# A change to a kernel

A Trainium2 kernel in raw Bass. Each change is traced through the code before it is run; then its result is given, and at the end why.

## The inputs

From the reference program:

~~~python
kernel_name = 'mk_gnn_resnorm_d4_gnn_r32_5c7e2c'
~~~

The reference program's inputs, by name, type and shape:

~~~text
x: float32 [3125, 96]
src: int32 [103125]
dst: int32 [103125]
edge_attr_96: float32 [103125, 96]
edge_weight: float32 [103125]
L0_gnn_weight: float32 [96, 96]
L0_gnn_bias: float32 [96]
L1_gnn_W1: float32 [96, 96]
L1_gnn_b1: float32 [96]
L1_gnn_W2: float32 [96, 96]
L1_gnn_b2: float32 [96]
L1_gnn_W3: float32 [96, 96]
L1_gnn_b3: float32 [96]
L2_gnn_W1: float32 [96, 96]
L2_gnn_b1: float32 [96]
L2_gnn_W2: float32 [96, 96]
L2_gnn_b2: float32 [96]
L2_gnn_gn1_w: float32 [96]
L2_gnn_gn1_b: float32 [96]
L2_gnn_gn1_a: float32 [96]
L2_gnn_gn2_w: float32 [96]
L2_gnn_gn2_b: float32 [96]
L2_gnn_gn2_a: float32 [96]
L3_gnn_Wq: float32 [96, 96]
L3_gnn_bq: float32 [96]
L3_gnn_Wk: float32 [96, 96]
L3_gnn_bk: float32 [96]
L3_gnn_We: float32 [96, 96]
L3_gnn_be: float32 [96]
L3_gnn_Wv: float32 [96, 96]
L3_gnn_bv: float32 [96]
~~~

## The kernel

This version passes the check below. Parts that the changes do not touch are left out, as marked.

~~~python
from contextlib import ExitStack
import numpy as np
import concourse.bass as bass
from concourse import mybir
F32 = mybir.dt.float32
BF16 = mybir.dt.bfloat16
I32 = mybir.dt.int32
ALU = mybir.AluOpType
ACT = mybir.ActivationFunctionType
AX = mybir.AxisListType
P = 128
HALF_P = P // 2
N = 3125
D = 96
# ... lines 15 to 17 left out
NT = -(-N // P)
NPAD = NT * P
LAST = N - (NT - 1) * P
COLS = 3136
# ... lines 22 to 25 left out
PB = 5
G = 8
NG = -(-E // (P * G))
ET = NG * G
# ... lines 30 to 67 left out
    def sem(self, name):
        self.sems.append(self.nc.alloc_semaphore(f"{self.name}_{name}"))
        return self.sems[-1]
# ... lines 71 to 90 left out
def build_adjacency(nc, key, dst_i, w_cols, src_flat, dst_flat, key_dram, dstf_dram, adj):
    ctx = ExitStack()
    with ctx:
        mem = Phase(nc, ctx, "build_adjacency")
        zero = mem.sb("zero", [P, COLS])
        w = mem.sb("w", [P, ET])
        rest = mem.sb("rest", [P, ET])
# ... lines 98 to 106 left out
        before = mem.sb("before", [P, P], BF16)
# ... lines 108 to 160 left out
        def _(pool):
# ... lines 162 to 168 left out
            def scatter(g, s, first=False):
                pool.wait_ge(pay_ready, g + 1)
                if not first:
# ... lines 172 to 212 left out
        def _(dve):
# ... lines 214 to 216 left out
            nc.vector.tensor_copy(rest[:], dst_i[:])
            dve.drain()
            nc.vector.scalar_tensor_tensor(key[:], key[:], float(COLS), rest[:], ALU.mult, ALU.add)
# ... lines 220 to 229 left out
            nc.vector.tensor_tensor(key_off[:].rearrange("p (g k) -> p g k", k=G),
                                    key[:].rearrange("p (g k) -> p g k", k=G),
                                    dump[:].unsqueeze(1).broadcast_to((P, NG, G)), ALU.subtract)
            nc.vector.tensor_tensor(rest[:], w[:], wv[:, :, 2], ALU.subtract)
            dve.drain()
            nc.vector.tensor_copy(wv[:, :, 3], rest[:])
            dve.drain()
            nc.vector.tensor_tensor(w[:], rest[:], wv[:, :, 3], ALU.subtract)
# ... lines 238 to 240 left out
            def compare(g, s, use, first=False):
                dve.wait_ge(row_landed[s], 16 * (use + 1))
                if not first:
# ... lines 244 to 252 left out
            def finish(g, s, first=False):
                dve.wait_ge(sums_ready, g + 1)
                if not first:
# ... lines 256 to 275 left out
def layer_norm_stats(nc, dve, act_mem, x, mean, sd, var_ready, sd_ready, n):
# ... lines 277 to 281 left out
    nc.vector.tensor_tensor(dif[:], st[:, :, 1], st[:, :, 4], ALU.subtract)
# ... lines 283 to 292 left out
def layer_norm(nc, dve, act_mem, x, out, mean, sd, var_ready, sd_ready, n):
    layer_norm_stats(nc, dve, act_mem, x, mean, sd, var_ready, sd_ready, n)
    for t in range(NT):
        last = nc.vector.tensor_scalar(out[:, t, :], x[:, t, :], mean[:, t:t + 1], sd[:, t:t + 1], ALU.subtract, ALU.mult)
    return last
def first_pass(nc, x_nm, adj, adj_count, adj_weight, x, agg):
    ctx = ExitStack()
    with ctx:
        mem = Phase(nc, ctx, "first_pass")
# ... lines 302 to 308 left out
        acc = mem.ps("acc", [P, NB * BANK])
# ... lines 310 to 345 left out
        def _(act):
            def split(t, s, use, first=False):
                act.wait_ge(pair_landed[s], 16 * (use + 1))
                if not first:
# ... lines 350 to 361 left out
            nc.scalar.copy(agg[0:D + 2, 0:HALF], acc[0:D + 2, 0:HALF])
        @block.tensor
        def _(pe):
            def multiply(t, s, first=False, ends=False):
# ... lines 366 to 368 left out
                for lo, hi in BLOCKS:
                    nc.tensor.matmul(acc[0:D + 2, lo:hi], lhs[s][:], count[:, s, lo:hi], start=first, stop=False)
# ... lines 371 to 380 left out
        def _(dve):
# ... lines 382 to 387 left out
            def scale(t, s, use, first=False):
                dve.wait_ge(pair_landed[s], 16 * (use + 1))
                if not first:
# ... lines 391 to 410 left out
def add_edges(nc, key, dst_f, ring_col, in_reach, parts, hi_f, strip, x_lanes, ident, ci, x, w_blocks, c_blocks, last_stored):
    ctx = ExitStack()
    with ctx:
        mem = Phase(nc, ctx, "add_edges")
# ... lines 415 to 555 left out
        def _(pe):
# ... lines 557 to 559 left out
            def spots(g):
                why = "the first node of the place of a tile in the reach of its four, cut off at its end"
# ... lines 562 to 592 left out
        def _(dve):
            nc.vector.tensor_scalar(hi_f[:], hi_f[:], 12582912.0, None, ALU.subtract).then_inc(hi_f_ready, 1)
            nc.vector.tensor_tensor(parts[:, 2, :], parts[:, 2, :], parts[:, 3, :].bitcast(BF16)[:, 0:ET], ALU.subtract).then_inc(rest_ready, 1)
# ... lines 596 to 615 left out
            def places(g, s, half):
                n, m = PLACES // 2, G // 2
                table = place2[:, bass.ds(g * G + half * m, m), :].unsqueeze(2).broadcast_to((P, m, n, 2))
                row = place_of[:].rearrange("p (a two) -> p a two", two=2).unsqueeze(1).broadcast_to((P, m, n, 2))
                nc.vector.tensor_tensor(pairs(hot[s][:, half * m:(half + 1) * m, :], n), row, table, ALU.is_equal).then_inc(hot_ready, 1)
# ... lines 621 to 695 left out
            nc.vector.tensor_tensor(third2[:], parts[:, 2, :].unsqueeze(2).broadcast_to((P, ET, 2)),
                                    piece[:].unsqueeze(2).broadcast_to((P, ET, 2)), ALU.subtract)
# ... lines 698 to 712 left out
def graph_layers(nc, w_blocks, c_blocks, weights, rows, columns, kvq_w, kvq_b, kv_dram, q3_dram, ident, ci, x, eps, last_stored):
# ... lines 714 to 717 left out
    CHUNKS = NT // PB
    D3 = 3 * D
    ctx = ExitStack()
    with ctx:
        mem = Phase(nc, ctx, "graph_layers")
# ... lines 723 to 733 left out
        g3 = mem.sb("g3", [P, NT, D3], BF16)
        crow = mem.sb("crow", [NT, NT, LANES], BF16)
        rest = [mem.sb(f"rest{s}", [P, PB, D]) for s in range(2)]
        wkvq = mem.sb("wkvq", [D + 1, D3])
        none = mem.sb("none", [P, 2 * D])
        none_b = mem.sb("none_b", [P, QPARTS * D], BF16)
        wsb = [mem.sb(f"w{k}", [D + (k == 0), D]) for k in range(PASSES)]
        bias_row = [None] + [mem.sb(f"b{k}", [P, D]) for k in range(1, 4)]
        cols = mem.sb("cols", [D, 8])
        one_b = mem.sb("one_b", [NT, 1], BF16)
        one_f = mem.sb("one_f", [NT, 1])
        no_in = mem.sb("no_in", [P, NT])
        cj = mem.sb("cj", [P, NT])
        dis = mem.sb("dis", [P, NT])
        pos = mem.sb("pos", [P, NT])
        st = mem.sb("st", [P, 6])
        mv = mem.sb("mv", [P, 2])
        sd = mem.sb("sd", [P, 1])
        gmv = mem.sb("gmv", [D, 2])
        gs = mem.sb("gs", [D, 8])
        st5 = mem.sb("st5", [P, PB, 6])
        mean5 = mem.sb("mean5", [P, PB])
        dif5 = mem.sb("dif5", [P, PB])
        var5 = mem.sb("var5", [P, PB])
        sd5 = mem.sb("sd5", [P, PB])
        shift5 = mem.sb("shift5", [P, PB])
        y5 = [mem.sb(f"y5_{s}", [P, PB, D]) for s in range(2)]
        acc = [mem.ps(f"acc{s}", [P, BANK]) for s in range(2)]
# ... lines 762 to 767 stand in the diff
        consts_ready = mem.sem("consts_ready")
        w_landed = [mem.sem(f"w_landed{s}") for s in range(W_SLOTS)]
        c_landed = [mem.sem(f"c_landed{s}") for s in range(C_SLOTS)]
        rest_ready = mem.sem("rest_ready")
        piece_ready = mem.sem("piece_ready")
        g3_ready = mem.sem("g3_ready")
        g_ready = mem.sem("g_ready")
        in_ps = mem.sem("in_ps")
        w_deg_ps = mem.sem("w_deg_ps")
        cj_max = mem.sem("cj_max")
        cj_sqrt = mem.sem("cj_sqrt")
        dis_max = mem.sem("dis_max")
        dis_sqrt = mem.sem("dis_sqrt")
        dis_ready = mem.sem("dis_ready")
        acc_done = mem.sem("acc_done")
        sums_read = mem.sem("sums_read")
        h_ready = mem.sem("h_ready")
        h_turned = mem.sem("h_turned")
        agg_ready = mem.sem("agg_ready")
        prod_done = mem.sem("prod_done")
        prod_read = mem.sem("prod_read")
        prod_copied = mem.sem("prod_copied")
        var_ready = mem.sem("var_ready")
        sd_ready = mem.sem("sd_ready")
        x_ready = mem.sem("x_ready")
        no_msg_ready = mem.sem("no_msg_ready")
        x_turned = mem.sem("x_turned")
        feat_ready = mem.sem("feat_ready")
        gvar_ready = mem.sem("gvar_ready")
        gsd_ready = mem.sem("gsd_ready")
        gscale_ready = mem.sem("gscale_ready")
        relu_ready = mem.sem("relu_ready")
        hT_ready = mem.sem("hT_ready")
        hT_turned = mem.sem("hT_turned")
        turn_read = mem.sem("turn_read")
        var5_ready = mem.sem("var5_ready")
        sd5_ready = mem.sem("sd5_ready")
# ... lines 805 to 812 stand in the diff
        none_ready = mem.sem("none_ready")
        q_high = mem.sem("q_high")
        q_rest = mem.sem("q_rest")
        q_middle = mem.sem("q_middle")
        q3_ready = mem.sem("q3_ready")
        tables_stored = mem.sem("tables_stored")
        mem.sems.append(last_stored)
        block = ctx.enter_context(nc.Block())
        L = LANES
        xT = w_tab[3][:].rearrange("p t c -> p (t c)")
        def kvq(c):
            at = (c % 2) * PB * D3
            return w_tab[c // 2][0:L].rearrange("p t c -> p (t c)")[:, at:at + PB * D3].rearrange("p (j d) -> p j d", d=D3)
        def count_job(j):
            return j // NT not in WEIGHTED
        def w_index(j):
            return j - NT
        def c_index(j):
            return j if j < NT else j - 3 * NT
        def chunk(c):
            return slice(PB * c, PB * (c + 1))
        def nodes(b):
            return slice(L * b, L * (b + 1))
        @block.sync
        def _(sp):
            c_rows = c_blocks[:, L + 1, :].rearrange("b (t c) -> t b c", c=P)[:, :, 0:L]
            def load(j):
                if count_job(j):
                    n, s = c_index(j), c_index(j) % C_SLOTS
                    if n >= C_SLOTS:
                        before = n - C_SLOTS if n - C_SLOTS < NT else n - C_SLOTS + 3 * NT
                        sp.wait_ge(acc_done, before + 1)
# ... lines 845 to 849 left out
                    sp.dma_start(w_tab[s][:].rearrange("p t c -> p (t c)"), w_blocks[j % NT]).then_inc(w_landed[s], 16)
            load(0)
            sp.dma_start(crow[:, 0:NT - 1, :], c_rows[:, 0:NT - 1, :]).then_inc(crow_loaded, 16)
            load(1)
            for k in range(PASSES):
                sp.dma_start(wsb[k][0:D], weights[k]).then_inc(loaded, 16)
            sp.dma_start(wsb[0][D:D + 1], rows[0].unsqueeze(0)).then_inc(loaded, 16)
            for k in range(1, 4):
                sp.dma_start(bias_row[k][:], rows[k].partition_broadcast(P)).then_inc(loaded, 16)
            for k in range(8):
                sp.dma_start(cols[:, k:k + 1], columns[k].unsqueeze(1)).then_inc(loaded, 16)
            sp.dma_start(wkvq[0:D, :], kvq_w).then_inc(loaded, 16)
            sp.dma_start(wkvq[D:D + 1, :], kvq_b).then_inc(loaded, 16)
            sp.wait_ge(last_stored, 32)
            sp.dma_start(crow[:, NT - 1, :], c_rows[:, NT - 1, :]).then_inc(crow_loaded, 16)
            sp.dma_start(wrow[:], w_blocks[:, L + 1, :].rearrange("b (t c) -> t b c", c=L)).then_inc(wrow_loaded, 16)
            for j in range(2, JOBS):
                load(j)
            sp.wait_ge(none_ready, 2)
            sp.dma_start(kv_dram[N:NPAD, :], none[0:NPAD - N, :]).then_inc(tables_stored, 16)
            sp.dma_start(q3_dram[N:N + P, :], none_b[:]).then_inc(tables_stored, 16)
            for c in range(CHUNKS):
                hi = PB * (c + 1)
                sp.wait_ge(kvq_read[0], (hi + 1) // 2)
                sp.wait_ge(kvq_read[1], hi // 2)
                area = slice(PB * L * c, PB * L * (c + 1))
                sp.dma_start(kv_dram[area, :].rearrange("(t p) c -> p t c", p=L), kvq(c)[:, :, 0:2 * D]).then_inc(tables_stored, 16)
                sp.wait_ge(q3_ready, c + 1)
                sp.dma_start(q3_dram[area, :].rearrange("(t p) c -> p t c", p=L), g3[0:L, chunk(c), :]).then_inc(tables_stored, 16)
# ... lines 879 to 885 stand in the diff
                whole, left = kvq(c)[:, :, 2 * D:D3], rest[0][0:L]
                if c > 0:
                    pool.wait_ge(q3_ready, c)
                nc.gpsimd.tensor_copy(g3[0:L, chunk(c), 0:D], whole).then_inc(q_high, 1)
                pool.wait_ge(q_high, c + 1)
                nc.gpsimd.tensor_tensor(left, whole, g3[0:L, chunk(c), 0:D], ALU.subtract).then_inc(q_rest, 1)
                pool.wait_ge(q_rest, c + 1)
                nc.gpsimd.tensor_copy(g3[0:L, chunk(c), D:2 * D], left).then_inc(q_middle, 1)
                pool.wait_ge(q_middle, c + 1)
                nc.gpsimd.tensor_tensor(g3[0:L, chunk(c), 2 * D:D3], left, g3[0:L, chunk(c), D:2 * D], ALU.subtract).then_inc(q3_ready, 1)
        @block.scalar
        def _(act):
            def split(n, source):
                nc.scalar.copy(g3[0:L, chunk(n % CHUNKS), 0:D], source).then_inc(piece_ready, 1)
            def split_on(n):
                act.wait_ge(rest_ready, n + 1)
                nc.scalar.copy(g3[0:L, chunk(n % CHUNKS), D:2 * D], rest[n % 2][0:L]).then_inc(piece_ready, 1)
            for n in range(CHUNKS):
                act.wait_ge(hT_ready, n + 1)
                split(n, y5[n % 2][0:L])
                split_on(n)
            act.wait_ge(cj_max, 1)
            nc.scalar.activation(cj[:], cj[:], ACT.Sqrt).then_inc(cj_sqrt, 1)
            def own_rows(b):
                nc.scalar.activation(no_msg[b % 2][0:L], x[0:L, b, :], ACT.Copy, scale=no_in[0:L, b:b + 1]).then_inc(no_msg_ready, 1)
            own_rows(0)
            def deviation(b):
                act.wait_ge(var_ready, b + 1)
                nc.scalar.activation(sd[:], mv[:, 1:2], ACT.Sqrt, bias=eps[:, 0:1]).then_inc(sd_ready, 1)
            def first_g(b):
                act.wait_ge(x_ready, b + 1)
                if b == 0:
                    act.wait_ge(dis_ready, 1)
                nc.scalar.activation(g[0][0:L, b, :], x[0:L, b, :], ACT.Copy, scale=dis[0:L, b:b + 1]).then_inc(g_ready, 1)
            def out_copies(c):
# ... lines 921 to 931 stand in the diff
                    if j < NT - 1:
                        own_rows(j + 1)
                    if k in WEIGHTED:
                        act.wait_ge(acc_done, j + 1)
                        nc.scalar.copy(aggT[j % 2][0:D], acc[j % 2][0:D, 0:L]).then_inc(agg_ready, 1)
                    else:
                        act.wait_ge(h_turned, c_index(j) + 1)
                        nc.scalar.copy(aggT[j % 2][0:D], turn[j % 2][0:D, 0:L]).then_inc(agg_ready, 1)
                    if k == 0:
                        if b > 0:
                            deviation(b - 1)
                        if b == 2:
                            act.wait_ge(dis_max, 1)
                            nc.scalar.activation(dis[:], dis[:], ACT.Sqrt).then_inc(dis_sqrt, 1)
                        if b > 2:
                            first_g(b - 3)
                        if b == NT - 1:
                            deviation(b)
                            for late in range(b - 2, NT):
                                first_g(late)
                    elif k == 3:
                        act.wait_ge(var_ready, NT + b + 1)
                        nc.scalar.activation(sd[:], mv[:, 1:2], ACT.Sqrt, bias=eps[:, 0:1]).then_inc(sd_ready, 1)
                        act.wait_ge(x_turned, b + 1)
                        nc.scalar.copy(feat[1][:, nodes(b)], turn[j % 2][0:D, 0:L]).then_inc(feat_ready, 1)
                    elif k > 3:
                        act.wait_ge(prod_done, j + 1)
                        nc.scalar.copy(feat[k % 2][:, nodes(b)], prod[j % 2][0:D, 0:L]).then_inc(prod_copied, 1)
                if k > 3:
                    i = k - 4
                    act.wait_ge(gvar_ready, i + 1)
                    nc.scalar.activation(gs[:, 1:2], gs[:, 0:1], ACT.Sqrt, bias=eps[0:D, 1:2]).then_inc(gsd_ready, 1)
                    act.wait_ge(gscale_ready, i + 1)
                    def relu(c):
                        area = slice(c * PB * L, (c + 1) * PB * L)
# ... lines 967 to 982 stand in the diff
                            for u in range(PB):
                                done = nc.scalar.activation(x[0:L, PB * c + u, :], y5[c % 2][0:L, u, :], ACT.Identity,
                                                            bias=shift5[0:L, u:u + 1], scale=sd5[0:L, u:u + 1])
# ... lines 986 to 992 stand in the diff
            def turned(j):
                if count_job(j):
                    pe.wait_ge(h_ready, c_index(j) + 1)
                    if 4 * NT <= j < 4 * NT + 2:
                        pe.wait_ge(feat_ready, NT - 1 + j % NT)
                    nc.tensor.transpose(turn[j % 2][0:D, 0:L], h[j % 2][0:L, :], ident[0:L, 0:L]).then_inc(h_turned, 1)
            def product(j):
                k, b = divmod(j, NT)
                if j == 0:
                    pe.wait_ge(loaded, 16 * (PASSES + 4 + 8 + 2))
                pe.wait_ge(agg_ready, j + 1)
                if j >= 2:
                    if (j - 2) // NT > 3:
                        pe.wait_ge(prod_copied, j - 2 - 4 * NT + 1)
                    else:
                        pe.wait_ge(prod_read, j - 2 + 1)
                out = prod[j % 2]
                if k > 3:
                    nc.tensor.matmul(out[0:D, 0:L], wsb[k][:], aggT[j % 2][0:D], start=True, stop=True).then_inc(prod_done, 1)
                else:
                    rows_in = D + (k == 0)
                    nc.tensor.matmul(out[0:L, 0:D], aggT[j % 2][0:rows_in], wsb[k][:], start=True, stop=True).then_inc(prod_done, 1)
            def x_turn(j):
                if j // NT == 3:
# ... lines 1017 to 1021 left out
            def main(j, t):
# ... lines 1023 to 1033 left out
                if b == 0:
                    if k == 0 and t % PB == 0:
                        pe.wait_ge(g3_ready, t // PB + 1)
                    if k == 4:
                        pe.wait_ge(g3_ready, CHUNKS + t + 1)
                    if k == 5 and t % PB == 0:
                        pe.wait_ge(g3_ready, CHUNKS + NT + t // PB + 1)
                return nc.tensor.matmul(acc[j % 2][:, 0:D3], c_tab[s][0:L, t, :], g3[0:L, t, :], start=t == 0, stop=t == NT - 1)
            pe.wait_ge(consts_ready, 1)
            for j in range(JOBS):
# ... lines 1044 to 1049 left out
                for t in range(NT):
# ... lines 1051 to 1053 left out
                    if j == 0 and t == NT - 1:
                        pe.wait_ge(crow_loaded, 32)
                        for i in range(NT):
                            row = nc.tensor.matmul(deg[0][0:L, i:i + 1], crow[:, i, :], one_b[:], start=True, stop=True)
                        row.then_inc(in_ps, 1)
                    if j == 2 and t == 3:
                        pe.wait_ge(wrow_loaded, 16)
                        for i in range(NT):
                            row = nc.tensor.matmul(deg[1][0:L, i:i + 1], wrow[:, i, :], one_f[:], start=True, stop=True)
                        row.then_inc(w_deg_ps, 1)
                    at = (8, 16) if count_job(j) else (6, 10)
                    fresh = b == 0 and k in (4, 5)
                    if j >= 1 and not (b == 0 and k == 5):
                        if t == at[0] and count_job(j - 1):
                            turned(j - 1)
                        if t == at[1 if count_job(j - 1) else 0]:
                            product(j - 1)
                        if t == 21:
                            x_turn(j - 1)
                if b == NT - 1 and k > 3:
                    turned(j)
                    product(j)
                    def half(c):
                        pe.wait_ge(hT_ready, CHUNKS * (k - 3) + c + 1)
                        if c >= 2 and k == 4:
                            pe.wait_ge(rest_ready, CHUNKS + c - 1)
                        if c >= 2 and k == 5:
                            pe.wait_ge(turn_read, c - 1)
                        for u in range(PB):
                            t = PB * c + u
                            last = nc.tensor.transpose(turn[c % 2][0:L, u * D:(u + 1) * D], feat[k % 2][:, nodes(t)], ident[0:D, 0:D])
# ... lines 1085 to 1116 stand in the diff
                return a[0:L, b:b + 1]
            def spread(a, c):
                return a[0:L, chunk(c)].unsqueeze(2).broadcast_to((L, PB, D))
            def split(n, source):
                dve.wait_ge(piece_ready, 2 * n + 1)
                nc.vector.tensor_tensor(rest[n % 2][0:L], source, g3[0:L, chunk(n % CHUNKS), 0:D], ALU.subtract).then_inc(rest_ready, 1)
            def split_on(n):
                dve.wait_ge(piece_ready, 2 * n + 2)
                nc.vector.tensor_tensor(g3[0:L, chunk(n % CHUNKS), 2 * D:D3], rest[n % 2][0:L], g3[0:L, chunk(n % CHUNKS), D:2 * D],
                                        ALU.subtract).then_inc(g3_ready, 1)
                dve.drain()
            nc.vector.memset(none[:], 0.0).then_inc(none_ready, 1)
            nc.vector.memset(none_b[:], 0.0).then_inc(none_ready, 1)
            for s in range(2):
                nc.vector.memset(aggT[s][D:D + 1, :], 1.0)
            nc.vector.memset(one_b[:], 1.0)
            nc.vector.memset(one_f[:], 1.0)
            dve.drain()
            dve.sem_inc(consts_ready, 1)
            def scaled(c):
                nc.vector.tensor_tensor(y5[c % 2][0:L], x[0:L, chunk(c), :], spread(ci, c), ALU.mult).then_inc(hT_ready, 1)
            scaled(0)
            for c in range(CHUNKS):
                dve.drain()
                if c + 1 < CHUNKS:
# ... lines 1142 to 1145 left out
            split_on(CHUNKS - 1)
            dve.wait_ge(in_ps, 1)
            dve.wait_ge(last_stored, 32)
            nc.vector.tensor_scalar(pos[0:L], deg[0][0:L, 0:NT], 0.0, None, ALU.is_gt)
            nc.vector.tensor_scalar(no_in[0:L], deg[0][0:L, 0:NT], 0.0, None, ALU.is_le)
            nc.vector.memset(cj[:], 1.0)
            dve.drain()
            nc.vector.tensor_scalar(cj[0:L], deg[0][0:L, 0:NT], 1.0, None, ALU.max)
# ... lines 1154 to 1160 left out
            def sums(j):
# ... lines 1162 to 1165 left out
                pieces = acc[j % 2][0:L, 0:D3].rearrange("p (k c) -> p c k", k=3)
# ... lines 1167 to 1175 left out
            def normalise(j, n):
# ... lines 1177 to 1186 left out
                nc.vector.tensor_scalar(x[0:L, b, :], a[0:L], mv[0:L, 0:1], sd[0:L], ALU.subtract, ALU.mult).then_inc(x_ready, 1)
            def finish(j):
                k, b = divmod(j, NT)
                dve.wait_ge(prod_done, j + 1)
                out = prod[j % 2][0:L, 0:D]
# ... lines 1192 to 1205 left out
                nc.vector.tensor_copy(g3[0:L, b, 0:D], x[0:L, b, :])
                dve.drain()
                nc.vector.tensor_tensor(z[0:L], x[0:L, b, :], g3[0:L, b, 0:D], ALU.subtract)
                dve.drain()
                nc.vector.tensor_copy(g3[0:L, b, D:2 * D], z[0:L])
                dve.drain()
                nc.vector.tensor_tensor(g3[0:L, b, 2 * D:D3], z[0:L], g3[0:L, b, D:2 * D], ALU.subtract).then_inc(g3_ready, 1)
            def degrees():
                dve.wait_ge(w_deg_ps, 1)
                nc.vector.tensor_scalar(dis[0:L], deg[1][0:L, 0:NT], 1.0, None, ALU.add)
# ... lines 1216 to 1229 left out
            def scales(i):
# ... lines 1231 to 1238 left out
                nc.vector.tensor_tensor(gs[:, 7:8], gs[:, 5:6], gs[:, 6:7], ALU.subtract)
                dve.drain()
                nc.vector.tensor_tensor(gs[:, 7:8], gs[:, 7:8], gs[:, 7:8], ALU.mult)
                dve.drain()
                nc.vector.tensor_tensor(gs[:, 0:1], gs[:, 7:8], gmv[:, 1:2], ALU.add).then_inc(gvar_ready, 1)
                dve.wait_ge(gsd_ready, i + 1)
                nc.vector.reciprocal(gs[:, 2:3], gs[:, 1:2])
                dve.drain()
                nc.vector.tensor_tensor(gs[:, 3:4], gs[:, 2:3], gw, ALU.mult)
                nc.vector.tensor_tensor(gs[:, 4:5], b, gs[:, 6:7], ALU.subtract)
                dve.drain()
                nc.vector.tensor_tensor(gs[:, 4:5], gs[:, 4:5], gs[:, 3:4], ALU.mult)
                dve.drain()
                nc.vector.tensor_tensor(gs[:, 4:5], gs[:, 4:5], gb, ALU.add).then_inc(gscale_ready, 1)
            def residual(i, c):
                area = slice(c * PB * L, (c + 1) * PB * L)
                dve.wait_ge(relu_ready, CHUNKS * i + c + 1)
                mine, other = feat[i % 2], feat[1 - i % 2]
                nc.vector.tensor_tensor(mine[:, area], mine[:, area], other[:, area], ALU.add).then_inc(hT_ready, 1)
            def rows_of(c):
                return turn[c % 2][0:L, 0:PB * D].rearrange("p (j d) -> p j d", d=D)
            def layer_out(c):
                a = y5[c % 2]
                dve.wait_ge(hT_turned, CHUNKS + c + 1)
                nc.vector.tensor_tensor(a[0:L], rows_of(c), x[0:L, chunk(c), :], ALU.add).then_inc(turn_read, 1)
# ... lines 1264 to 1271 stand in the diff
                nc.vector.tensor_tensor(var5[0:L], st5[0:L, :, 2], st5[0:L, :, 5], ALU.add)
                dve.drain()
                nc.vector.tensor_tensor(dif5[0:L], dif5[0:L], dif5[0:L], ALU.mult)
# ... lines 1275 to 1295 stand in the diff
            dve.drain()
            sums(0)
            for j in range(1, NT):
                sums(j)
                finish(j - 1)
                dve.drain()
                if j == 2:
                    degrees()
            finish(NT - 1)
            for j in range(NT, 4 * NT):
                finish(j)
                dve.drain()
            for i in range(2):
                first = (4 + i) * NT
                sums(first)
# ... lines 1311 to 1325 stand in the diff
                            split_on(CHUNKS + c - 1)
                    else:
# ... lines 1328 to 1335 stand in the diff
        mem = Phase(nc, ctx, "first_layer_out")
        xT = mem.sb("xT", [D, NPAD])
        xw = mem.sb("xw", [P, NT, D])
        w0 = mem.sb("w0", [D, D])
        bias = mem.sb("bias0", [P, D])
        degs = mem.sb("degs", [P, NT, 2])
        loop = mem.sb("loop", [P, NT, P])
        has_in = mem.sb("has_in", [P, NT])
        no_in = mem.sb("no_in", [P, NT])
        cj = mem.sb("cj", [P, NT])
        stats = (mem.sb("st", [P, NT, 6]), mem.sb("dif", [P, NT]), mem.sb("var", [P, NT]))
        mean = mem.sb("mean", [P, NT])
        sd = mem.sb("sd", [P, NT])
        acc = mem.ps("acc", [P, NB * BANK])
        small = mem.ps("small", [P, NT, 2])
        loaded = mem.sem("loaded")
        set_up = mem.sem("set_up")
        loop_landed = mem.sem("loop_landed")
        loop_ready = mem.sem("loop_ready")
        loop_stored = mem.sem("loop_stored")
        xT_ps = mem.sem("xT_ps")
        xT_ready = mem.sem("xT_ready")
        xw_ps = mem.sem("xw_ps")
        xw_ready = mem.sem("xw_ready")
# ... lines 1360 to 1367 left out
        def _(sp):
# ... lines 1369 to 1371 left out
            whole = blocks[:, 0:P * COLS].rearrange("t (p c) -> p t c", p=P)[:, :, 0:P]
            rest = adj_weight[N - LAST:N, N - LAST:N]
            sp.dma_start(loop[:, 0:NT - 1, :], whole).then_inc(loop_landed, 16)
            sp.dma_start(loop[0:LAST, NT - 1, 0:LAST], rest).then_inc(loop_landed, 16)
            sp.wait_ge(loop_ready, 1)
            sp.dma_start(whole, loop[:, 0:NT - 1, :]).then_inc(loop_stored, 16)
            sp.dma_start(rest, loop[0:LAST, NT - 1, 0:LAST]).then_inc(loop_stored, 16)
            sp.wait_ge(loop_stored, 32)
        @block.scalar
        def _(act):
            act.wait_ge(xT_ps, 1)
            nc.scalar.copy(xT[:], acc[0:D, 0:NPAD]).then_inc(xT_ready, 1)
# ... lines 1384 to 1388 left out
        def _(pe):
# ... lines 1390 to 1398 left out
            pe.wait_ge(xT_ready, 1)
            for t in range(NT):
                at = node_cols(t)
                last = nc.tensor.matmul(acc[:, at:at + D], xT[:, t * P:(t + 1) * P], w0[:], start=True, stop=True)
# ... lines 1403 to 1441 left out
def convolutions(nc, adj_count, adj_weight, weights, rows, columns, ident, x, w_deg, eps):
# ... lines 1443 to 1446 left out
    with ctx:
        mem = Phase(nc, ctx, "convolutions")
# ... lines 1449 to 1452 left out
        xT = mem.sb("xT2", [D, NPAD])
# ... lines 1454 to 1466 left out
        acc = mem.ps("acc2", [P, NB * BANK])
# ... lines 1468 to 1510 left out
        def _(act):
            act.wait_ge(dis_max, 1)
            nc.scalar.activation(dis[:], dis[:], ACT.Sqrt).then_inc(dis_sqrt, 1)
            for k in range(PASSES):
                def hand_over(i):
                    act.wait_ge(g_ready, NG_READY * k + i + 1)
                    for j in range(SLOTS):
                        if not (k == 0 and isinstance(i, int)):
                            act.wait_ge(tiles_done, k * NT + SLOTS * i + j - SLOTS + 1)
                        nc.scalar.copy(lhs[j][:], g[:, bass.ds(SLOTS * i + j, 1), :].squeeze(1)).then_inc(lhs_ready, 1)
# ... lines 1521 to 1524 left out
                nc.scalar.copy(agg[:, 0:HALF], acc[0:D, 0:HALF]).then_inc(agg_ready, 1)
# ... lines 1526 to 1585 left out
        def _(dve):
# ... lines 1587 to 1601 left out
            for k in range(PASSES):
                dve.wait_ge(sums_ready, k + 1)
                nc.vector.tensor_copy(agg[:, HALF:N], acc[0:D, HALF:N]).then_inc(agg_ready, 1)
                if k < W_PASSES:
# ... lines 1606 to 1630 left out
                    if k == W_PASSES - 1:
# ... lines 1632 to 1635 left out
                        nc.vector.tensor_copy(xT[:], acc[0:D, 0:NPAD]).then_inc(turned_read, 1)
# ... lines 1637 to 1650 left out
                nc.vector.tensor_tensor(gs[:, 7:8], gs[:, 5:6], gs[:, 6:7], ALU.subtract)
# ... lines 1652 to 1659 left out
                nc.vector.tensor_tensor(gs[:, 4:5], b, gs[:, 6:7], ALU.subtract)
# ... lines 1661 to 1664 left out
                for h, (lo, hi) in enumerate(((0, HALF), (HALF, N))):
                    dve.wait_ge(relu_ready, 2 * n + h + 1)
                    nc.vector.tensor_tensor(agg[:, lo:hi], agg[:, lo:hi], xT[:, lo:hi], ALU.add).then_inc(hT_ready, 1)
                dve.drain()
                if n == 0:
                    nc.vector.tensor_copy(xT[:, 0:N], agg[:, 0:N])
# ... lines 1671 to 1682 left out
def examine_edges(nc, src_i, dst_i, dst_cols, src_cols, dst_flat, w_cols, dstf_dram, key, dst_f, rel, minus_node, first_node,
                  in_reach, is_sorted, parts, hi_f, ring_col, strip, ident, eps):
    ctx = ExitStack()
    with ctx:
        mem = Phase(nc, ctx, "examine_edges")
# ... lines 1688 to 1709 left out
        ps_out = mem.ps("ps_out", [1, 4])
# ... lines 1711 to 1780 left out
        def _(pe):
# ... lines 1782 to 1785 left out
            nc.tensor.matmul(ps_out[:], ones[:, 0:1], outside[:], start=True, stop=True).then_inc(out_ps, 1)
        @block.vector
        def _(dve):
# ... lines 1789 to 1802 left out
            nc.vector.tensor_scalar(lane[:], lane[:], 12582912.0, None, ALU.subtract)
# ... lines 1804 to 1808 left out
            nc.vector.tensor_tensor(repeat[:], dst_f[:, 0:ET - 2], dst_f[:, 2:ET], ALU.subtract)
            nc.vector.tensor_scalar(turn[:], by_four(dst_f[0:1])[:, :, 0], 1.0 / RING, -0.499, ALU.mult, ALU.add)
            dve.wait_ge(block_f_ready, 1)
            nc.vector.tensor_tensor(in_block[:], dst_f[:], block_f[:].rearrange("p w k -> p (w k)")[:, ROUND:ROUND + ET], ALU.subtract).then_inc(in_block_ready, 1)
# ... lines 1813 to 1816 left out
            nc.vector.tensor_scalar(turn[:], turn[:], 12582912.0, None, ALU.subtract)
# ... lines 1818 to 1824 left out
            nc.vector.tensor_tensor(by_four(reach[:]), by_four(ps_first[:, 0:ET]), steps[:].unsqueeze(2).broadcast_to((P, NQ, Q4)), ALU.subtract)
            nc.vector.tensor_tensor(by_four(rel[:]), by_four(dst_f[:]), steps[:].unsqueeze(2).broadcast_to((P, NQ, Q4)), ALU.subtract)
# ... lines 1827 to 1829 left out
            nc.vector.tensor_tensor(dst_f[:], rel[:], reach[:], ALU.subtract)
# ... lines 1831 to 1839 left out
            nc.vector.reduce_sum(verdict[:], ps_out[:], axis=AX.X)
# ... lines 1841 to 1843 left out
def attention_tables(nc, kvq_w, kvq_b, kv_dram, q_dram, ident, x):
    ctx = ExitStack()
    with ctx:
        mem = Phase(nc, ctx, "attention_tables")
        xT = mem.sb("axT", [D + 1, NPAD])
        wkvq = mem.sb("awkvq", [D + 1, 3 * D])
        kvq = mem.sb("akvq", [P, NT, 3 * D])
        zero = mem.sb("tzero", [P, D])
        acc = mem.ps("acc3", [P, 4 * BANK])
        loaded = mem.sem("loaded")
        ones_ready = mem.sem("ones_ready")
        xT_ps = mem.sem("xT_ps")
        xT_ready = mem.sem("xT_ready")
        kvq_ps = mem.sem("kvq_ps")
        kvq_read = [mem.sem("kvq_read_act"), mem.sem("kvq_read_dve")]
# ... lines 1859 to 1862 left out
        def _(sp):
            sp.dma_start(wkvq[0:D, :], kvq_w).then_inc(loaded, 16)
            sp.dma_start(wkvq[D:D + 1, :], kvq_b).then_inc(loaded, 16)
            sp.wait_ge(ones_ready, 1)
            sp.dma_start(q_dram[NPAD:Q_ROWS, :], zero[:]).then_inc(tables_stored, 16)
            sp.wait_ge(kvq_read[0], NT // 2 + 1)
            sp.wait_ge(kvq_read[1], NT // 2)
            sp.dma_start(kv_dram.rearrange("(t p) c -> p t c", p=P), kvq[:, :, 0:2 * D]).then_inc(tables_stored, 16)
            sp.dma_start(q_dram[0:NPAD, :].rearrange("(t p) c -> p t c", p=P), kvq[:, :, 2 * D:3 * D]).then_inc(tables_stored, 16)
            sp.wait_ge(tables_stored, 48)
        @block.scalar
        def _(act):
            act.wait_ge(xT_ps, 1)
            nc.scalar.copy(xT[0:D, 0:H * P], acc[0:D, 0:H * P]).then_inc(xT_ready, 1)
            act.wait_ge(xT_ps, 2)
            nc.scalar.copy(xT[0:D, H * P:NPAD], acc[0:D, 0:NPAD - H * P]).then_inc(xT_ready, 1)
            for t in range(0, NT, 2):
                act.wait_ge(kvq_ps, t + 1)
                at = (t % 4) * BANK
                nc.scalar.copy(kvq[:, t, :], acc[:, at:at + 3 * D]).then_inc(kvq_read[0], 1)
        @block.tensor
        def _(pe):
            for t in range(NT):
                if t == H:
                    last.then_inc(xT_ps, 1)
                    pe.wait_ge(xT_ready, 1)
# ... lines 1889 to 1891 left out
            pe.wait_ge(xT_ready, 2)
            pe.wait_ge(ones_ready, 1)
            pe.wait_ge(loaded, 32)
            for t in range(NT):
                if t >= 4:
                    pe.wait_ge(kvq_read[t % 2], t // 2 - 1)
                at = (t % 4) * BANK
                nc.tensor.matmul(acc[:, at:at + 3 * D], xT[:, t * P:(t + 1) * P], wkvq[:], start=True, stop=True).then_inc(kvq_ps, 1)
        @block.vector
        def _(dve):
            nc.vector.memset(zero[:], 0.0)
            nc.vector.memset(xT[D:D + 1, :], 1.0).then_inc(ones_ready, 1)
            for t in range(1, NT, 2):
                dve.wait_ge(kvq_ps, t + 1)
                at = (t % 4) * BANK
                nc.vector.tensor_copy(kvq[:, t, :], acc[:, at:at + 3 * D]).then_inc(kvq_read[1], 1)
def attention_windowed(nc, attr_T, we, src_i, rel, minus_node, first_node, dstf_dram, kv_dram, q3_dram, ident, x, eps, out):
    BANKS = 3
    ctx = ExitStack()
    with ctx:
        mem = Phase(nc, ctx, "attention_windowed")
# ... lines 1913 to 1924 left out
        prod = mem.sb("vprod", [P, Q4, D])
# ... lines 1926 to 1941 left out
        ones_ready = mem.sem("ones_ready")
# ... lines 1943 to 1964 left out
        L = LANES
# ... lines 1966 to 1969 left out
        def _(sp):
            sp.dma_start(wes[:], we).then_inc(loaded, 16)
            sp.wait_ge(ones_ready, 1)
# ... lines 1973 to 2125 left out
        def _(dve):
            nc.vector.memset(one[:], 1.0).then_inc(one_ready, 1)
            nc.vector.memset(attr[D:D + 1, :, :], 1.0).then_inc(ones_ready, 1)
# ... lines 2129 to 2139 left out
            def attend(i, s):
# ... lines 2141 to 2143 left out
                nc.vector.tensor_tensor(prod[:], kv[s][:, :, 0:D], ps_q[s % BANKS][:], ALU.mult)
                dve.drain()
                nc.vector.tensor_tensor(prod[:], prod[:], ps_e[s % BANKS][:], ALU.mult)
                dve.drain()
                nc.vector.reduce_sum(score[:].rearrange("p k h -> p (k h)"), prod[:].rearrange("p k (h c) -> p (k h) c", c=HD), axis=AX.X)
# ... lines 2149 to 2176 left out
            def normalise(t):
# ... lines 2178 to 2180 left out
                nc.vector.tensor_scalar(x[0:L, bass.ds(t, 1), :].squeeze(1), res[0:L], mv[0:L, 0:1], sd[0:L], ALU.subtract, ALU.mult).then_inc(out_ready, 1)
# ... lines 2182 to 2214 left out
def attention_general(nc, attr_T, we, src_i, dst_i, dstf_dram, kv_dram, q_dram, sums_dram, total):
    ctx = ExitStack()
    with ctx:
        mem = Phase(nc, ctx, "attention_general")
# ... lines 2219 to 2222 left out
        before = mem.sb("abefore", [P, P])
# ... lines 2224 to 2236 left out
        prod = mem.sb("prod", [P, Q4, D])
# ... lines 2238 to 2263 left out
        def _(sp):
            sp.dma_start(wes[:], we).then_inc(loaded, 16)
            sp.wait_ge(attr_ones, 1)
            def load(q, s, first=False):
                if not first:
# ... lines 2269 to 2282 left out
        def _(pool):
# ... lines 2284 to 2310 left out
            def step(q, s, first=False):
                pool.wait_ge(prep_ready, q + 1)
                if not first:
# ... lines 2314 to 2330 left out
        def _(act):
# ... lines 2332 to 2334 left out
            def step(q, s, first=False):
# ... lines 2336 to 2338 left out
                if not first:
                    for k in range(Q4):
                        act.wait_ge(row_landed[k], 16 * (q - 1))
                nc.scalar.copy(pay[s][:], ps_m[s][:]).then_inc(pay_ready, 1)
# ... lines 2343 to 2348 left out
        def _(pe):
            pe.wait_ge(loaded, 16)
            def edges(q, s, use, first=False):
                pe.wait_ge(edges_landed[s], 32 * (use + 1))
                if not first:
# ... lines 2354 to 2357 left out
            def add_up(q, s, first=False):
                pe.wait_ge(msg_ready, q + 1)
                if not first:
# ... lines 2361 to 2378 left out
        def _(dve):
# ... lines 2380 to 2385 left out
            nc.vector.tensor_scalar(dst_off[:], dstf[:], dump[:], None, ALU.subtract)
            def prepare(q, s, use, first=False):
                dve.wait_ge(edges_landed[s], 32 * (use + 1))
                if not first:
# ... lines 2390 to 2405 left out
            def attend(q, s, use, first=False):
                dve.wait_ge(kv_landed[s], 32 * Q4 * (use + 1))
                nc.vector.tensor_tensor(prod[:], kv[s][:, :, 0:D], qg[s][:], ALU.mult)
                dve.drain()
                dve.wait_ge(e_ready, q + 1)
                nc.vector.tensor_tensor(prod[:], prod[:], ps_e[s][:], ALU.mult)
                dve.drain()
                nc.vector.reduce_sum(score[:].rearrange("p k h -> p (k h)"), prod[:].rearrange("p k (h c) -> p (k h) c", c=HD), axis=AX.X)
# ... lines 2414 to 2438 left out
        mem = Phase(nc, ctx, "attention_out")
# ... lines 2440 to 2573 left out
~~~

## The check

Each version is built for the chip and then run in the instruction-level simulator with its race detector on. The run must end, and the outputs must be finite and agree with the reference within bounds. A version can fail by a data race, a semaphore race, a deadlock, NaN or inf, wrong values, a read of memory that it has not written, or a refusal by the build. The simulator fills memory that was never written with NaN and refuses most reads of bytes that still belong to an earlier tile.

## Change 1, to the kernel above

~~~diff
--- before.py
+++ after.py
@@ -762,6 +762,7 @@
         turn = [mem.ps(f"turn{s}", [P, BANK]) for s in range(2)]
         prod = [mem.ps(f"prod{s}", [P, BANK]) for s in range(2)]
         deg = [mem.ps(f"deg{s}", [P, BANK]) for s in range(2)]
+        ps_out = [deg[0], deg[1], acc[1], prod[1]]
         loaded = mem.sem("loaded")
         crow_loaded = mem.sem("crow_loaded")
         wrow_loaded = mem.sem("wrow_loaded")
@@ -805,8 +806,7 @@
         shift5_ready = mem.sem("shift5_ready")
         out_ready = mem.sem("out_ready")
         out_turned = mem.sem("out_turned")
-        xT_act = mem.sem("xT_act")
-        xT_dve = mem.sem("xT_dve")
+        xT_ready = mem.sem("xT_ready")
         ones_ready = mem.sem("ones_ready")
         kvq_ps = mem.sem("kvq_ps")
         kvq_read = [mem.sem("kvq_read_act"), mem.sem("kvq_read_dve")]
@@ -879,7 +879,7 @@
             sp.wait_ge(tables_stored, 16 * (2 + 2 * CHUNKS))
         @block.gpsimd
         def _(pool):
-            for c in range(CHUNKS):
+            for c in range(CHUNKS - 1):
                 hi = PB * (c + 1)
                 pool.wait_ge(kvq_read[0], (hi + 1) // 2)
                 pool.wait_ge(kvq_read[1], hi // 2)
@@ -921,11 +921,12 @@
                 for t in range(PB * c, PB * (c + 1)):
                     if t % 2 == 0:
                         act.wait_ge(kvq_ps, t + 1)
-                        nc.scalar.copy(kvq(c)[:, t - PB * c, :], deg[t % 2][0:L, 0:D3]).then_inc(kvq_read[0], 1)
+                        nc.scalar.copy(kvq(c)[:, t - PB * c, :], ps_out[t % len(ps_out)][0:L, 0:D3]).then_inc(kvq_read[0], 1)
             def xT_copy(c):
                 act.wait_ge(out_turned, c + 1)
                 at = PB * c * L
-                nc.scalar.copy(xT[0:D, at:at + 4 * L], acc[c % 2][0:D, 0:4 * L]).then_inc(xT_act, 1)
+                nc.scalar.copy(xT[0:D, at:at + 4 * L], acc[0][0:D, 0:4 * L])
+                nc.scalar.copy(xT[0:D, at + 4 * L:at + PB * L], prod[0][0:D, 0:L]).then_inc(xT_ready, 1)
             for k in range(PASSES):
                 for b in range(NT):
                     j = k * NT + b
@@ -967,16 +968,15 @@
                         nc.scalar.activation(feat[k % 2][:, area], feat[k % 2][:, area], ACT.Relu, bias=gs[:, 4:5],
                                              scale=gs[:, 3:4]).then_inc(relu_ready, 1)
                     relu(0)
+                    relu(1)
                     for c in range(CHUNKS):
-                        if c + 1 < CHUNKS:
-                            relu(c + 1)
+                        if c + 2 < CHUNKS:
+                            relu(c + 2)
                         if k == 4:
                             act.wait_ge(hT_turned, c + 1)
                             split(CHUNKS + c, turn[c % 2][0:L, 0:PB * D].rearrange("p (j d) -> p j d", d=D))
                             split_on(CHUNKS + c)
                         else:
-                            if c > 0:
-                                xT_copy(c - 1)
                             act.wait_ge(var5_ready, c + 1)
                             nc.scalar.activation(sd5[:], var5[:], ACT.Sqrt, bias=eps[:, 0:1]).then_inc(sd5_ready, 1)
                             act.wait_ge(shift5_ready, c + 1)
@@ -986,7 +986,7 @@
                             done.then_inc(out_ready, 1)
                             if c > 0:
                                 out_copies(c - 1)
-            xT_copy(CHUNKS - 1)
+                            xT_copy(c)
             out_copies(CHUNKS - 1)
         @block.tensor
         def _(pe):
@@ -1085,32 +1085,29 @@
                         last.then_inc(hT_turned, 1)
                     def out_turn(c):
                         pe.wait_ge(out_ready, c + 1)
-                        if c >= 2:
-                            pe.wait_ge(xT_act, c - 1)
-                            pe.wait_ge(xT_dve, c - 1)
+                        if c >= 1:
+                            pe.wait_ge(xT_ready, c)
                         for u in range(PB):
-                            into = acc[c % 2][0:D, u * L:(u + 1) * L] if u < 4 else prod[c % 2][0:D, 0:L]
+                            into = acc[0][0:D, u * L:(u + 1) * L] if u < 4 else prod[0][0:D, 0:L]
                             last = nc.tensor.transpose(into, x[0:L, PB * c + u, :], ident[0:L, 0:L])
                         last.then_inc(out_turned, 1)
                     def out_product(c):
-                        pe.wait_ge(xT_act, c + 1)
-                        pe.wait_ge(xT_dve, c + 1)
+                        pe.wait_ge(xT_ready, c + 1)
                         if c == 0:
                             pe.wait_ge(ones_ready, 1)
                         for t in range(PB * c, PB * (c + 1)):
-                            if t >= 2:
-                                pe.wait_ge(kvq_read[t % 2], t // 2)
-                            nc.tensor.matmul(deg[t % 2][0:L, 0:D3], xT[0:D + 1, t * L:(t + 1) * L], wkvq[:], start=True, stop=True).then_inc(kvq_ps, 1)
+                            if t >= len(ps_out):
+                                pe.wait_ge(kvq_read[t % 2], t // 2 - 1)
+                            nc.tensor.matmul(ps_out[t % len(ps_out)][0:L, 0:D3], xT[0:D + 1, t * L:(t + 1) * L], wkvq[:], start=True, stop=True).then_inc(kvq_ps, 1)
                     half(0)
+                    half(1)
                     for c in range(CHUNKS):
-                        if c + 1 < CHUNKS:
-                            half(c + 1)
                         if k == 5:
-                            if c > 0:
-                                out_product(c - 1)
                             out_turn(c)
-                    if k == 5:
-                        out_product(CHUNKS - 1)
+                        if c + 2 < CHUNKS:
+                            half(c + 2)
+                        if k == 5:
+                            out_product(c)
         @block.vector
         def _(dve):
             def column(a, b):
@@ -1264,8 +1261,6 @@
                 dve.drain()
                 for u in range(PB):
                     nc.vector.bn_stats(st5[0:L, u, :], a[0:L, u, :])
-                if c > 0:
-                    xT_copy(c - 1)
                 dve.drain()
                 nc.vector.tensor_tensor(mean5[0:L], st5[0:L, :, 1], st5[0:L, :, 4], ALU.add)
                 nc.vector.tensor_tensor(dif5[0:L], st5[0:L, :, 1], st5[0:L, :, 4], ALU.subtract)
@@ -1275,21 +1270,19 @@
                 nc.vector.tensor_scalar(var5[0:L], var5[0:L], 1.0 / D, None, ALU.mult)
                 dve.drain()
                 nc.vector.scalar_tensor_tensor(var5[0:L], dif5[0:L], 0.25, var5[0:L], ALU.mult, ALU.add).then_inc(var5_ready, 1)
+                if c + 2 < CHUNKS:
+                    residual(1, c + 2)
                 dve.wait_ge(sd5_ready, c + 1)
                 nc.vector.reciprocal(sd5[0:L], sd5[0:L])
                 dve.drain()
                 nc.vector.scalar_tensor_tensor(shift5[0:L], mean5[0:L], -0.5, sd5[0:L], ALU.mult, ALU.mult).then_inc(shift5_ready, 1)
                 if c > 0:
                     out_copies(c - 1)
-            def xT_copy(c):
-                dve.wait_ge(out_turned, c + 1)
-                at = (PB * c + 4) * L
-                nc.vector.tensor_copy(xT[0:D, at:at + L], prod[c % 2][0:D, 0:L]).then_inc(xT_dve, 1)
             def out_copies(c):
                 for t in range(PB * c, PB * (c + 1)):
                     if t % 2 == 1:
                         dve.wait_ge(kvq_ps, t + 1)
-                        nc.vector.tensor_copy(kvq(c)[:, t - PB * c, :], deg[t % 2][0:L, 0:D3]).then_inc(kvq_read[1], 1)
+                        nc.vector.tensor_copy(kvq(c)[:, t - PB * c, :], ps_out[t % len(ps_out)][0:L, 0:D3]).then_inc(kvq_read[1], 1)
             nc.vector.memset(mv[:], 1.0)
             nc.vector.memset(var5[:], 1.0)
             nc.vector.memset(dis[:], 1.0)
@@ -1311,15 +1304,16 @@
                 for j in range(first + 1, first + NT):
                     sums(j)
                     stats(j - 1)
+                    if i == 1 and j == first + 3:
+                        nc.vector.memset(xT[D:D + 1, :], 1.0).then_inc(ones_ready, 1)
                 stats(first + NT - 1)
                 scales(i)
-                if i == 1:
-                    nc.vector.memset(xT[D:D + 1, :], 1.0).then_inc(ones_ready, 1)
                 residual(i, 0)
+                residual(i, 1)
                 for c in range(CHUNKS):
-                    if c + 1 < CHUNKS:
-                        residual(i, c + 1)
                     if i == 0:
+                        if c + 2 < CHUNKS:
+                            residual(i, c + 2)
                         dve.wait_ge(hT_turned, c + 1)
                         split(CHUNKS + c, rows_of(c))
                         if c > 0:
@@ -1328,8 +1322,18 @@
                         layer_out(c)
                 if i == 0:
                     split_on(2 * CHUNKS - 1)
-            xT_copy(CHUNKS - 1)
             out_copies(CHUNKS - 1)
+            c = CHUNKS - 1
+            dve.wait_ge(kvq_read[0], (NT + 1) // 2)
+            dve.wait_ge(kvq_read[1], NT // 2)
+            whole, left = kvq(c)[:, :, 2 * D:D3], rest[1][0:L]
+            nc.vector.tensor_copy(g3[0:L, chunk(c), 0:D], whole)
+            dve.drain()
+            nc.vector.tensor_tensor(left, whole, g3[0:L, chunk(c), 0:D], ALU.subtract)
+            dve.drain()
+            nc.vector.tensor_copy(g3[0:L, chunk(c), D:2 * D], left)
+            dve.drain()
+            nc.vector.tensor_tensor(g3[0:L, chunk(c), 2 * D:D3], left, g3[0:L, chunk(c), D:2 * D], ALU.subtract).then_inc(q3_ready, 1)
 def first_layer_out(nc, ws, biases, ident, adj_weight, x, agg, w_deg, eps):
     ctx = ExitStack()
     with ctx:
~~~

### Trace

1. Hunks in order.
 - `ps_out = [deg[0], deg[1], acc[1], prod[1]]`: four PSUM banks under a new list.
 - Semaphores `xT_act` and `xT_dve` become `xT_ready`.
 - GpSimd loop: `range(CHUNKS)` becomes `range(CHUNKS - 1)`.
 - ACT: `out_copies` reads `ps_out[t % 4]`; `xT_copy` reads `acc[0]` and `prod[0]`; `relu` runs two chunks ahead; `xT_copy(c)` moves to the end of trip c.
 - PE: `out_turn` uses `acc[0]`/`prod[0]`; `out_product` uses four banks; `half` runs two ahead.
 - DVE: `xT_copy` removed; `residual(1, c + 2)` inside `layer_out`; ones memset moved to `j == first + 3`; the last chunk's q split moved to the tail, with `rest[1]`, `g3` and `q3_ready`.

2. Constants. `N = 3125` and NT = 25 (3125/128 rounded up); `PB` = 5, so CHUNKS = 5. `nodes(b)` with NT tiles gives L = 125. D3 = 288 floats, under the 512 of a bank.

3. Are the four output banks free? The last job is j = 149, so `acc[1]` and `prod[1]` hold its results. `sums(149)` reads `acc[1]` before the `h_ready` that `turned(149)` awaits, so PE knows that read is over. `prod[1]` is copied by ACT before `relu`, and `half` waits on `hT_ready`, which follows `relu_ready`. `deg` was last read by `degrees()` in pass 0. `acc[0]` and `prod[0]` belong to j = 148 and are covered likewise. Each engine therefore has a bank to itself when `out_turn(0)` starts.

4. Bank reuse in `out_product`. For t = 4 the wait is `kvq_read[0] >= 1`, the read of t = 0. For t = 13 it is `kvq_read[1] >= 5`, tiles 1, 3, 5, 7, 9, and 13 - 4 = 9. For t = 24 it is `kvq_read[0] >= 11`, through tile 20. All exact.

5. `xT_ready`. Only ACT increments it, on the second copy; the first copy precedes it on the same engine, and the skill page on PSUM calls ScalarE's queue strict FIFO. Columns `at` to `at + 4*L` (500 floats) and then up to `at + PB * L` cover five tiles. `out_turn(c)` waits for c, so `acc[0]` and `prod[0]` have been read before they are rewritten. `out_product(c)` waits for c + 1.

6. The ones row. The memset at j = 128 follows `sums(128)`, which needs that job's accumulation, later on PE than every weighted job (j < 100). `xT` is `w_tab[3]`, read before `out_product` only by weighted jobs. `ones_ready` still reaches 1 before `out_product(0)`. Nothing here fails; the allocation lines of `w_tab` are left out.

7. Can the last layer deadlock? Trip c = 0:
 - ACT runs relu 0, 1, 2, then waits `var5_ready` 1.
 - DVE has residual 0, 1, then `layer_out(0)` after `half(0)`; it gives `var5_ready`, then residual 2 (relu 2 is already issued), then `shift5_ready`.
 - ACT gives `out_ready` 1; PE does `out_turn(0)`, ACT `xT_copy(0)`, PE `half(2)` (needs `turn_read` 1 and `hT_ready` 13, both given) and `out_product(0)`.
 - At t = 4 PE waits for `kvq_read[0]` 1. ACT gives it in trip 1, which needs `layer_out(1)`, which needs `half(1)`, already done.

8. Trip c = 3: `half(3)` was issued after `out_turn(1)`, so `layer_out(3)` runs; the copies of chunk 2 on ACT and DVE release `out_product(2)`; `out_turn(3)` follows. Last trip c = 4 has no `half` or `residual` to issue; the final `out_copies(4)` on both engines release t = 24. No cycle. In pass 4, `half(c + 2)` waits `rest_ready` 5 + c + 1, given by DVE's split of c, so that closes too.

9. Shared small buffers. Is `y5[c % 2]` rewritten while ACT reads it? `layer_out(c + 2)` waits for `half(c + 2)`, which PE issues after `out_turn(c)` waited `out_ready` c + 1, the end of ACT's read. `shift5` is rewritten only after `sd5_ready` of the next chunk, which ACT raises after its earlier activations.

10. DVE tail. Waits: `kvq_read[0] >= 13` and `kvq_read[1] >= 12`, matching 13 even and 12 odd tiles, so `kvq(4)` is complete. `rest[1]` is separate from GpSimd's `rest[0]`, `g3` chunk 4 is separate from chunks 0 to 3, and drains separate the four operations. The data of chunk 4 is sound. The final write carries `q3_ready`.

11. `q3_ready` now has two writers. GpSimd's last operation of c = 0..3 increments it with `.then_inc(q3_ready, 1)`; DVE's tail increments it once. The readers count intermediate values: GpSimd's `pool.wait_ge(q3_ready, c)` for c = 1..3 and SP's `sp.wait_ge(q3_ready, c + 1)` for c = 0..4. Is DVE's increment ordered after GpSimd's fourth?
 - DVE's waits before it are `kvq_read[0]`, `kvq_read[1]` and `kvq_ps`, raised by ACT, DVE and PE.
 - GpSimd's chunk 3 starts at `kvq_read[0] >= 10`, `kvq_read[1] >= 10` and then performs four operations. No printed wait of ACT, PE or DVE in this tail depends on a GpSimd increment.
 
 So DVE may add its one while GpSimd stands at 3. The value 4 can then mean "chunks 0 to 3" or "chunks 0 to 2 and chunk 4".

12. Consequence. SP's wait for 4 guards `q3_dram[area, :]` from `g3[0:L, chunk(3), :]`. If DVE's increment meets it, that DMA reads chunk 3 while GpSimd writes it. Before the change a single engine raised the count in order. The Trainium skill's overview says engines run in parallel and synchronize only through semaphores, so likely timing (GpSimd starting chunk 3 earlier) is no order. SP's wait for 5 still needs all five, so the end of the count is safe, but the wait for 4 is not.

13. Weighing. Bank reuse, `xT_ready`, the ones row and the look-ahead of two close. The fault is `q3_ready`: increments of GpSimd and DVE that nothing orders, with a wait for 4 that either can meet. It exists in the ordering whatever the timing of a run; the unguarded read of `g3` chunk 3 is its consequence. The forecast is that the race detector rejects the semaphore.

Verdict before the run: it fails with a semaphore race (chance of passing: 6 in 100).

### Result

The version failed with a semaphore race.

~~~text
SemaphoreRace: DVE (I-13496) increments semaphore 159:graph_layers_q3_ready from 4 to 5 and is not ordered after SP (I-5672)'s wait for it >= 1, which can be met by Pool (I-5704) (incremented it to 1) and also by this update: on hardware the wait may pass after either.
~~~

## Trying a fix

Step 11 found it: DVE (I-13496) is the tail's `then_inc(q3_ready, 1)`, unordered after Pool (I-5704) and SP (I-5672)'s wait for 1. A repair must place DVE's increment after Pool's fourth; a DVE wait for `CHUNKS - 1` does so for every intermediate count.

~~~diff
--- before.py
+++ after.py
@@ -1334,4 +1334,5 @@
             nc.vector.tensor_copy(g3[0:L, chunk(c), D:2 * D], left)
             dve.drain()
+            dve.wait_ge(q3_ready, CHUNKS - 1)
             nc.vector.tensor_tensor(g3[0:L, chunk(c), 2 * D:D3], left, g3[0:L, chunk(c), D:2 * D], ALU.subtract).then_inc(q3_ready, 1)
 def first_layer_out(nc, ws, biases, ident, adj_weight, x, agg, w_deg, eps):
~~~

Waits for 1 to 4 count only Pool's increments, and DVE's now follows all four, so it is safe for each of them. Pool's chunk 3 needs counts that ACT and DVE have already given before the new wait, and nothing there needs DVE's last increment, so no cycle appears. The count still ends at 5. A second fault hidden by the first, such as in the reused banks, is the remaining risk. Chance of passing: 90 in 100.

The patched version passed the check.

The pass confirms that one DVE wait for `CHUNKS - 1` on `q3_ready` settles the order; the patched version was not run on a chip. It cures the fault: DVE's increment now follows Pool's four, so it can stand in for none of them. It gives up the overlap of DVE's closing subtract with Pool's chunk 3, though the three operations before it stay free. The try says that a repair must place the increment after Pool's fourth; that is too strict, since DVE could also raise a semaphore of its own on which SP waits for the last chunk. In the printed lines of `graph_layers` no other semaphore is incremented by instructions of two engines.

## Why change 1 failed

The rule that decides the case is this: an increment that a `wait_ge` did not count, and that could also meet it, must be ordered after that wait or after the increments that it counted. Before the change Pool alone raised `q3_ready`, once a chunk and in order, and that protected SP's waits.

A chip is exposed: the Trainium skill's overview says engines synchronize only through semaphores, so if DVE came early SP could store `g3` before Pool finished the chunk. The failed version was not run on a chip, so how often that would happen is unknown.

The trace in hindsight. The forecast was right. Step 11 decided it and holds: two writers of `q3_ready`, and no wait of DVE that depends on Pool. One detail of step 8 is wrong: t = 24 waits on `kvq_read[0]` alone, so only ACT's final `out_copies(4)` releases it, not both engines. The same step credits the copies of chunk 2 on both engines with releasing `out_product(2)`: t = 10 to 13 wait for tiles 6 to 9 of chunk 1, and only t = 14 waits for a tile of chunk 2, tile 10, which ACT copies. The last sentence of step 3 is wrong too: PE writes each output bank and then ACT (even tiles) or DVE (odd tiles) reads it, so no engine has a bank to itself. Nothing in the verdict rests on these details.

Steps 11 to 13 stop short: they work out only the case where "GpSimd stands at 3" and the wait for 4. Nothing held DVE behind Pool's first increment either, so SP's waits for 1 to 4 and Pool's own waits for 1 to 3 were all exposed; the message names the wait for 1.

The patched version keeps the four banks, `xT_ready`, the early ones row and the look-ahead of two, so the check accepts them together. Step 3 leans on `h_ready` and step 6 on `acc_done`, whose lines in `sums` are left out.

To carry over. When part of a loop moves to another engine but keeps incrementing the same counting semaphore, check that the new increment is ordered after every lower-valued wait or after the increments which that wait counts; otherwise add a wait that orders it, or give the new writer its own semaphore.
